# A change to a kernel

A Trainium2 kernel in raw Bass. Each change is traced through the code before it is run; then its result is given, and at the end why.

## The inputs

The reference program's inputs, by name, type and shape:

~~~text
r_bottom_output: float32 [512, 128]
ids: int32 [512, 26]
tbl_0: float32 [1000, 128]
tbl_1: float32 [125000, 128]
tbl_2: float32 [1250, 128]
tbl_3: float32 [1250, 128]
tbl_4: float32 [1250, 128]
tbl_5: float32 [1250, 128]
tbl_6: float32 [1000, 128]
tbl_7: float32 [1250, 128]
tbl_8: float32 [1250, 128]
tbl_9: float32 [1250, 128]
tbl_10: float32 [12500, 128]
tbl_11: float32 [1000, 128]
tbl_12: float32 [12500, 128]
tbl_13: float32 [1250, 128]
tbl_14: float32 [1000, 128]
tbl_15: float32 [1250, 128]
tbl_16: float32 [1000, 128]
tbl_17: float32 [12500, 128]
tbl_18: float32 [1000, 128]
tbl_19: float32 [1250, 128]
tbl_20: float32 [1000, 128]
tbl_21: float32 [12500, 128]
tbl_22: float32 [12500, 128]
tbl_23: float32 [1250, 128]
tbl_24: float32 [1000, 128]
tbl_25: float32 [12500, 128]
W_top1: float32 [479, 512]
b_top1: float32 [512]
W_top2: float32 [512, 256]
b_top2: float32 [256]
W_top3: float32 [256, 1]
~~~

## The kernel

This version passes the check below.

~~~python
from contextlib import ExitStack
import concourse.bass as bass
from concourse import mybir
F32 = mybir.dt.float32
F32R = mybir.dt.float32r
I32 = mybir.dt.int32
ALU = mybir.AluOpType
ACT = mybir.ActivationFunctionType
ROWS = [1000, 125000, 1250, 1250, 1250, 1250, 1000, 1250, 1250, 1250, 12500, 1000, 12500,
        1250, 1000, 1250, 1000, 12500, 1000, 1250, 1000, 12500, 12500, 1250, 1000, 12500]
TABLES = len(ROWS)
P = 128
Q = 32
NQ = P // Q
BATCH = 512
BLOCKS = BATCH // P
D = 128
FEATS = TABLES + 1
ONEHOT = [f for f in range(TABLES) if ROWS[f] == min(ROWS)][:8]
GATHERED = [f for f in range(TABLES) if f not in ONEHOT]
VCH = 8
VROWS = min(ROWS) // VCH
ORDER = [0] + [1 + f for f in ONEHOT] + [1 + f for f in GATHERED]
DENSE = 1 + len(ONEHOT)
ACT_CODES = 1
TPT = 4
WIDE = len(GATHERED) % TPT
TILES = len(GATHERED) // TPT
SPAN = P // TPT // NQ
SPANS = Q // SPAN
GATHERS = WIDE + SPANS * TILES
PART = {"a": range(0, TILES // 2), "b": range(TILES // 2, TILES)}
KPAIR = (FEATS - 1) // 2
PAIRS = FEATS * KPAIR
KS = [(1, 6), (6, 10), (10, 14)]
ZCH = 3
ZROWS = PAIRS // ZCH
H1, H2 = 512, 256
N1, N2 = H1 // P, H2 // P
BANK = 512
GPB = SPAN // 2
def pair_rows():
    rows = []
    for k in range(1, KPAIR + 1):
        for f in range(FEATS):
            a, b = sorted((ORDER[f], ORDER[(f + k) % FEATS]))
            rows.append(a * FEATS - a * (a + 1) // 2 + b - a - 1)
    return rows
def build(nc, ids_gather, row_base, ids_onehot, bottom, table_rows, onehot_tables, w1_pairs, w1_bottom, b1,
          w2, b2, w3, out):
    with ExitStack() as ctx:
        def sb(name, shape, dt=F32):
            return ctx.enter_context(nc.sbuf_tensor(name, shape, dt))
        def psum(name, shape):
            return ctx.enter_context(nc.psum_tensor(name, shape, F32))
        def sem(name):
            return ctx.enter_context(nc.semaphore(name))
        NK = len(ONEHOT)
        ids_g = sb("ids_g", [P, BLOCKS * GATHERS], I32)
        base_sb = sb("base_sb", [P, BLOCKS * GATHERS], I32)
        rows_g = sb("rows_g", [P, BLOCKS * GATHERS], I32)
        ids_o = sb("ids_o", [NK, BATCH], I32)
        bottom_sb = sb("bottom_sb", [P, BLOCKS, D])
        w1p_sb = sb("w1p_sb", [ZROWS, ZCH, H1])
        w1b_sb = sb("w1b_sb", [P, H1])
        w2_sb = sb("w2_sb", [P, N1, H2])
        w3_sb = sb("w3_sb", [P, N2])
        b1_sb = sb("b1_sb", [P, N1])
        b2_sb = sb("b2_sb", [P, N2])
        ident = sb("ident", [P, P])
        first_ids = sb("first_ids", [VROWS, BATCH], I32)
        ids_r = sb("ids_r", [NK, BATCH], F32R)
        pick = sb("pick", [NK, NK, VROWS], F32R)
        ids_all = sb("ids_all", [VROWS, NK, BATCH])
        table = sb("table", [VROWS, NK, VCH, D])
        row_i = sb("row_i", [VROWS, VCH], I32)
        row_of = sb("row_of", [VROWS, VCH])
        minus_row = sb("minus_row", [VROWS, VCH])
        distance = sb("distance", [VROWS, BATCH])
        high = [sb(f"high{i}", [VROWS, VCH, D], F32R) for i in range(2)]
        low = [sb(f"low{i}", [VROWS, VCH, D], F32R) for i in range(2)]
        onehot = [sb(f"onehot{i}", [VROWS, VCH, BATCH], F32R) for i in range(2)]
        denseT = sb("denseT", [P, DENSE, BATCH])
        emb = sb("emb", [P, GATHERS, D])
        featT = sb("featT", [P, Q, NQ, Q])
        gram = sb("gram", [P, Q, FEATS])
        gramT = sb("gramT", [P, FEATS + KPAIR, Q])
        pairs = sb("pairs", [P, PAIRS])
        pairsT = sb("pairsT", [ZROWS, ZCH, P])
        h1T = sb("h1T", [P, N1, P])
        h2T = sb("h2T", [P, N2, P])
        y_sb = sb("y_sb", [1, BATCH])
        psT = {"a": psum("psTa", [P, 4, P]), "b": psum("psTb", [P, 4, P])}
        psG = [psum(f"psG{i}", [P, 2, BANK]) for i in range(2)]
        psZ = psum("psZ", [P, 4, P])
        psM = psum("psM", [P, 4, P])
        ids_in = sem("ids_in")
        first_ids_in = sem("first_ids_in")
        onehot_ids_in = sem("onehot_ids_in")
        ids_r_ready = sem("ids_r_ready")
        pick_ready = sem("pick_ready")
        spread_done = sem("spread_done")
        spread_out = sem("spread_out")
        bottom_in = sem("bottom_in")
        weights_in = sem("weights_in")
        table_in = [sem(f"table_in{k}") for k in range(NK)]
        rows_ready = sem("rows_ready")
        ident_zero = sem("ident_zero")
        ident_ready = sem("ident_ready")
        iota_done = sem("iota_done")
        row_of_ready = sem("row_of_ready")
        pad_ready = sem("pad_ready")
        high_ready = sem("high_ready")
        low_ready = sem("low_ready")
        onehot_dve = sem("onehot_dve")
        onehot_act = sem("onehot_act")
        distance_ready = sem("distance_ready")
        lookup_done = sem("lookup_done")
        lookup_out = sem("lookup_out")
        bottomT_done = sem("bottomT_done")
        bottomT_ready = sem("bottomT_ready")
        gathered = [sem(f"gathered{k}") for k in range(GATHERS)]
        transposed = {g: sem(f"transposed_{g}") for g in PART}
        feat_in = {g: sem(f"feat_in_{g}") for g in PART}
        wide_transposed = sem("wide_transposed")
        wide_in = sem("wide_in")
        dense_in = sem("dense_in")
        gram_done = sem("gram_done")
        gram_act = sem("gram_act")
        gram_dve = sem("gram_dve")
        gramT_ready = sem("gramT_ready")
        pairs_act = sem("pairs_act")
        pairs_dve = sem("pairs_dve")
        pairsT_done = sem("pairsT_done")
        pairsT_act = sem("pairsT_act")
        pairsT_dve = sem("pairsT_dve")
        h1_done = sem("h1_done")
        h1_act = sem("h1_act")
        h1_dve = sem("h1_dve")
        h2_done = sem("h2_done")
        h2_ready = sem("h2_ready")
        y_done = sem("y_done")
        y_ready = sem("y_ready")
        out_written = sem("out_written")
        WEIGHT_DMAS = 6
        def spread_psum(k):
            return (psZ, psM)[k % 2][0:VROWS].rearrange("p a b -> p (a b)")
        def gram_block(span, j):
            return psG[span % 2][Q * j:Q * (j + 1), :, 0:GPB * NQ * FEATS].rearrange(
                "p b (i s) -> p b i s", i=GPB)[:, :, :, j * FEATS:(j + 1) * FEATS]
        def gram_to(span, j):
            return gram[Q * j:Q * (j + 1), span * SPAN:(span + 1) * SPAN, :].rearrange(
                "p (b i) g -> p b i g", b=2)
        def feat_to(span, part):
            lo = DENSE + WIDE + TPT * PART[part].start
            hi = DENSE + WIDE + TPT * PART[part].stop
            return featT[:, span * SPAN:(span + 1) * SPAN, :, lo:hi].rearrange("p i j f -> p (i j) f")
        def feat_from(part):
            return psT[part][:, 0:len(PART[part]), :].rearrange("p q (f s) -> p s (q f)", f=TPT)
        def dense_from(t, span):
            return denseT[:, :, bass.ts(t, P)].rearrange("p f (j i) -> p i j f", j=NQ)[
                :, span * SPAN:(span + 1) * SPAN]
        def band(k0, k1):
            return bass.AP(gramT, k0 * Q, [[(FEATS + KPAIR) * Q, P], [Q, k1 - k0], [Q + 1, FEATS]])
        def pairs_to(k0, k1):
            return pairs[:, (k0 - 1) * FEATS:(k1 - 1) * FEATS].rearrange("p (k f) -> p k f", f=FEATS)
        block = ctx.enter_context(nc.Block())
        @block.sync
        def _(sp):
            sp.dma_start(ids_g[:], ids_gather).then_inc(ids_in, 16)
            sp.dma_start(base_sb[:], row_base).then_inc(ids_in, 16)
            sp.dma_start(first_ids[:], ids_onehot[0:1, :].to_broadcast([VROWS, BATCH])).then_inc(first_ids_in, 16)
            sp.dma_start(ids_o[:], ids_onehot).then_inc(onehot_ids_in, 16)
            for k in range(NK):
                if k >= 2:
                    sp.wait_ge(high_ready, k - 1)
                sp.dma_start(table[:, k], onehot_tables[k].rearrange("(p c) d -> p c d", c=VCH))\
                    .then_inc(table_in[k], 16)
                if k == 1:
                    sp.dma_start(bottom_sb[:], bottom.rearrange("(t p) d -> p t d", p=P)).then_inc(bottom_in, 16)
            sp.wait_ge(high_ready, NK)
            sp.dma_start(w1b_sb[:], w1_bottom).then_inc(weights_in, 16)
            sp.dma_start(w1p_sb[:], w1_pairs.rearrange("(c p) n -> p c n", c=ZCH)).then_inc(weights_in, 16)
            sp.dma_start(w2_sb[:], w2.rearrange("(c p) n -> p c n", c=N1)).then_inc(weights_in, 16)
            sp.dma_start(b1_sb[:], b1).then_inc(weights_in, 16)
            sp.dma_start(b2_sb[:], b2).then_inc(weights_in, 16)
            sp.dma_start(w3_sb[:], w3).then_inc(weights_in, 16)
            sp.wait_ge(y_ready, BLOCKS)
            sp.dma_start(out, y_sb[:]).then_inc(out_written, 16)
            sp.wait_ge(out_written, 16)
        @block.gpsimd
        def _(pool):
            nc.gpsimd.iota(row_i[:], pattern=[[1, VCH]], base=0, channel_multiplier=VCH).then_inc(iota_done, 1)
            nc.gpsimd.memset(ident[:], 0.0).then_inc(ident_zero, 1)
            pool.wait_ge(ident_zero, 1)
            nc.gpsimd.affine_select(out=ident[:], in_=ident[:], compare_op=ALU.not_equal, fill=1.0, base=0,
                                    pattern=[[-1, P]], channel_multiplier=1).then_inc(ident_ready, 1)
            pool.wait_ge(rows_ready, 1)
            def gather(t, k):
                if t > 0:
                    pool.wait_ge(gathered[k], 16 * t)
                col = t * GATHERS + k
                nc.gpsimd.indirect_dma_start(
                    out=emb[:, k, :], out_offset=None, in_=table_rows[:],
                    in_offset=bass.IndirectOffsetOnAxis(ap=rows_g[:, col:col + 1], axis=0),
                ).then_inc(gathered[k], 16)
            for t in range(BLOCKS):
                if t > 0:
                    pool.wait_ge(wide_transposed, t)
                for k in range(WIDE):
                    gather(t, k)
                for s in range(SPANS):
                    for part in PART:
                        if t > 0:
                            pool.wait_ge(transposed[part], SPANS * (t - 1) + s + 1)
                        for q in PART[part]:
                            gather(t, WIDE + s * TILES + q)
        @block.tensor
        def _(pe):
            def lookup(k):
                if k >= 2:
                    pe.wait_ge(lookup_out, k - 1)
                pe.wait_ge(high_ready, k + 1)
                for c in range(VCH):
                    if c < VCH - ACT_CODES:
                        pe.wait_ge(onehot_dve, k * (VCH - ACT_CODES) + c + 1)
                    else:
                        pe.wait_ge(onehot_act, k * ACT_CODES + c - (VCH - ACT_CODES) + 1)
                    nc.tensor.matmul(psG[k % 2][:, 0, :], high[k % 2][:, c, :], onehot[k % 2][:, c, :],
                                     start=(c == 0), stop=False)
                pe.wait_ge(low_ready, k + 1)
                for c in range(VCH):
                    last = nc.tensor.matmul(psG[k % 2][:, 0, :], low[k % 2][:, c, :], onehot[k % 2][:, c, :],
                                            start=False, stop=(c == VCH - 1))
                last.then_inc(lookup_done, 1)
            def transposes(t, s, first=False):
                for part in PART:
                    if not first:
                        pe.wait_ge(feat_in[part], SPANS * t + s)
                    if part == "a" and (s == 1 or s == 0 and first):
                        pe.wait_ge(wide_in, t + 1)
                    for n, q in enumerate(PART[part]):
                        k = WIDE + s * TILES + q
                        pe.wait_ge(gathered[k], 16 * t + 16)
                        last = nc.tensor.transpose(psT[part][:, n, :], emb[:, k, :], ident[:])
                    last.then_inc(transposed[part], 1)
            def wide_transposes(t):
                if isinstance(t, int) and t == 0:
                    pe.wait_ge(bottomT_ready, 1)
                else:
                    pe.wait_ge(feat_in["a"], SPANS * t + 1)
                for k in range(WIDE):
                    pe.wait_ge(gathered[k], 16 * t + 16)
                    last = nc.tensor.transpose(psT["a"][:, k, :], emb[:, k, :], ident[:])
                last.then_inc(wide_transposed, 1)
            def gram_products(t, s):
                for part in PART:
                    pe.wait_ge(feat_in[part], SPANS * t + s + 1)
                pe.wait_ge(wide_in, t + 1)
                pe.wait_ge(dense_in, SPANS * t + s + 1)
                for n in range(SPAN):
                    i = s * SPAN + n
                    col = n % GPB * NQ * FEATS
                    last = nc.tensor.matmul(
                        psG[s % 2][:, n // GPB, col:col + NQ * FEATS],
                        featT[:, i, :, :], featT[:, i, :, 0:FEATS], start=True, stop=True)
                last.then_inc(gram_done, 1)
            def taken_out(spans):
                pe.wait_ge(gram_act, spans)
                pe.wait_ge(gram_dve, spans)
            def pair_transposes(b):
                for c in range(ZCH):
                    if c == 0:
                        pe.wait_ge(pairs_dve, 2 * b + 1)
                    elif c == 1:
                        pe.wait_ge(pairs_act, b + 1)
                    else:
                        pe.wait_ge(pairs_dve, 2 * b + 2)
                    dst = psM[0:ZROWS, 0, :] if c == 2 else psZ[0:ZROWS, c, :]
                    last = nc.tensor.transpose(dst, pairs[:, c * ZROWS:(c + 1) * ZROWS], ident[:])
                    if c > 0:
                        last.then_inc(pairsT_done, 1)
            def layer1_bottom(b, n):
                nc.tensor.matmul(psG[n // 2][:, n % 2, 0:P], w1b_sb[:, n * P:(n + 1) * P],
                                 denseT[:, 0, bass.ts(b, P)], start=True, stop=False)
            def layer1_pairs(b):
                pe.wait_ge(pairsT_dve, b + 1)
                pe.wait_ge(pairsT_act, b + 1)
                for n in range(N1):
                    for c in range(ZCH):
                        last = nc.tensor.matmul(psG[n // 2][:, n % 2, 0:P], w1p_sb[:, c, n * P:(n + 1) * P],
                                                pairsT[:, c, :], start=False, stop=(c == ZCH - 1))
                    last.then_inc(h1_done, 1)
            def layer2(b):
                for c in range(N1):
                    if c % 2 == 0:
                        pe.wait_ge(h1_act, 2 * b + c // 2 + 1)
                    else:
                        pe.wait_ge(h1_dve, 2 * b + c // 2 + 1)
                    for m in range(N2):
                        last = nc.tensor.matmul((psM if m == 0 else psZ)[:, 0, :], w2_sb[:, c, m * P:(m + 1) * P],
                                                h1T[:, c, :], start=(c == 0), stop=(c == N1 - 1))
                        if c == N1 - 1:
                            last.then_inc(h2_done, 1)
            def layer3(b):
                pe.wait_ge(h2_ready, b + 1)
                for c in range(N2):
                    last = nc.tensor.matmul(psM[0:1, 1, :], w3_sb[:, c:c + 1], h2T[:, c, :],
                                            start=(c == 0), stop=(c == N2 - 1))
                last.then_inc(y_done, 1)
            pe.wait_ge(ids_r_ready, 1)
            pe.wait_ge(pick_ready, 1)
            for k in range(1, NK):
                if k >= 3:
                    pe.wait_ge(spread_out, k - 2)
                nc.tensor.matmul(spread_psum(k), pick[:, k, :], ids_r[:], start=True, stop=True)\
                    .then_inc(spread_done, 1)
            for k in range(NK):
                lookup(k)
                if k == 0:
                    pe.wait_ge(bottom_in, 16)
                    pe.wait_ge(ident_ready, 1)
                    for b in range(BLOCKS):
                        last = nc.tensor.transpose(psT["b"][:, b, :], bottom_sb[:, b, :], ident[:])
                    last.then_inc(bottomT_done, 1)
                elif k == 1:
                    wide_transposes(0)
                    transposes(0, 0, first=True)
                elif k <= SPANS:
                    transposes(0, k - 1)
            pe.wait_ge(pad_ready, 1)
            pe.wait_ge(lookup_out, NK)
            gram_products(0, 0)
            gram_products(0, 1)
            taken_out(1)
            gram_products(0, 2)
            transposes(1, 0)
            taken_out(2)
            gram_products(0, 3)
            wide_transposes(1)
            transposes(1, 1)
            pe.wait_ge(weights_in, 16 * WEIGHT_DMAS)
            def block_steps(t, last):
                taken_out(SPANS * t - 1)
                gram_products(t, 0)
                pair_transposes(t - 1)
                taken_out(SPANS * t)
                gram_products(t, 1)
                transposes(t, 2)
                taken_out(SPANS * t + 2)
                for n in range(N1):
                    layer1_bottom(t - 1, n)
                layer1_pairs(t - 1)
                pe.wait_ge(h1_act, 2 * t - 1)
                pe.wait_ge(h1_dve, 2 * t - 1)
                gram_products(t, 2)
                transposes(t, 3)
                if not last:
                    transposes(t + 1, 0)
                pe.wait_ge(h1_act, 2 * t)
                pe.wait_ge(h1_dve, 2 * t)
                gram_products(t, 3)
                if not last:
                    wide_transposes(t + 1)
                layer2(t - 1)
                if not last:
                    transposes(t + 1, 1)
                layer3(t - 1)
            with nc.tensor.Fori(1, BLOCKS - 1) as t:
                block_steps(t, False)
            block_steps(BLOCKS - 1, True)
            last_block = BLOCKS - 1
            taken_out(SPANS * BLOCKS - 1)
            layer1_bottom(last_block, 0)
            layer1_bottom(last_block, 1)
            taken_out(SPANS * BLOCKS)
            layer1_bottom(last_block, 2)
            layer1_bottom(last_block, 3)
            pair_transposes(last_block)
            layer1_pairs(last_block)
            layer2(last_block)
            layer3(last_block)
        @block.scalar
        def _(act):
            def split_high(k):
                if k >= 2:
                    act.wait_ge(lookup_done, k - 1)
                act.wait_ge(table_in[k], 16)
                nc.scalar.activation(high[k % 2][:], table[:, k], ACT.Copy).then_inc(high_ready, 1)
            def lookup_to_sbuf(k):
                act.wait_ge(lookup_done, k + 1)
                nc.scalar.activation(denseT[:, 1 + k, :], psG[k % 2][:, 0, :], ACT.Copy).then_inc(lookup_out, 1)
            def encode(k):
                act.wait_ge(row_of_ready, 2)
                if k == 0:
                    act.wait_ge(first_ids_in, 16)
                else:
                    act.wait_ge(spread_out, k)
                source = first_ids[:] if k == 0 else ids_all[:, k, :]
                for n in range(ACT_CODES):
                    c = VCH - ACT_CODES + n
                    if k + n > 0:
                        act.wait_ge(onehot_act, k * ACT_CODES + n)
                    nc.scalar.activation(distance[:], source, ACT.Abs, bias=minus_row[:, c:c + 1])\
                        .then_inc(distance_ready, 1)
                    act.wait_ge(distance_ready, k * ACT_CODES + n + 1)
                    nc.scalar.activation(onehot[k % 2][:, c, :], distance[:], ACT.Relu, scale=-1.0, bias=1.0)\
                        .then_inc(onehot_act, 1)
            def fill_wide(t):
                act.wait_ge(wide_transposed, t + 1)
                nc.scalar.activation(
                    featT[:, :, :, DENSE:DENSE + WIDE].rearrange("p i j f -> p (i j) f"),
                    psT["a"][:, 0:WIDE, :].rearrange("p f s -> p s f"), ACT.Copy).then_inc(wide_in, 1)
            def fill_dense(t, s):
                nc.scalar.activation(featT[:, s * SPAN:(s + 1) * SPAN, :, 0:DENSE], dense_from(t, s), ACT.Copy)\
                    .then_inc(dense_in, 1)
            def fill_gathered(t, s, part):
                act.wait_ge(transposed[part], SPANS * t + s + 1)
                nc.scalar.activation(feat_to(s, part), feat_from(part), ACT.Copy).then_inc(feat_in[part], 1)
            def take_gram(t, s):
                act.wait_ge(gram_done, SPANS * t + s + 1)
                nc.scalar.activation(gram_to(s, 0), gram_block(s, 0), ACT.Copy)
                nc.scalar.activation(gram_to(s, 1), gram_block(s, 1), ACT.Copy).then_inc(gram_act, 1)
            def pick_pairs(b):
                act.wait_ge(gramT_ready, b + 1)
                nc.scalar.activation(pairs_to(*KS[1]), band(*KS[1]), ACT.Copy).then_inc(pairs_act, 1)
            def pairsT_to_sbuf(b):
                act.wait_ge(pairsT_done, 2 * b + 2)
                nc.scalar.activation(pairsT[:, 2, :], psM[0:ZROWS, 0, :], ACT.Copy).then_inc(pairsT_act, 1)
            def relu1(b):
                for n in range(0, N1, 2):
                    act.wait_ge(h1_done, N1 * b + n + 1)
                    nc.scalar.activation(h1T[:, n, :], psG[n // 2][:, n % 2, 0:P], ACT.Relu,
                                         bias=b1_sb[:, n:n + 1]).then_inc(h1_act, 1)
            def relu2(b):
                for m in range(N2):
                    act.wait_ge(h2_done, N2 * b + m + 1)
                    last = nc.scalar.activation(h2T[:, m, :], (psM if m == 0 else psZ)[:, 0, :], ACT.Relu,
                                                bias=b2_sb[:, m:m + 1])
                last.then_inc(h2_ready, 1)
            def y_to_sbuf(b):
                act.wait_ge(y_done, b + 1)
                nc.scalar.activation(y_sb[:, bass.ts(b, P)], psM[0:1, 1, :], ACT.Copy).then_inc(y_ready, 1)
            def spread_to_sbuf(k):
                act.wait_ge(spread_done, k)
                nc.scalar.activation(ids_all[:, k, :], spread_psum(k), ACT.Copy).then_inc(spread_out, 1)
            act.wait_ge(ident_ready, 1)
            nc.scalar.activation(pick[:], ident[0:NK, 0:NK].unsqueeze(2).to_broadcast([NK, NK, VROWS]), ACT.Copy)\
                .then_inc(pick_ready, 1)
            for k in range(1, 3):
                spread_to_sbuf(k)
            split_high(0)
            encode(0)
            for k in range(3, 5):
                spread_to_sbuf(k)
            split_high(1)
            encode(1)
            for k in range(5, NK):
                spread_to_sbuf(k)
            for k in range(NK):
                lookup_to_sbuf(k)
                if k + 2 < NK:
                    split_high(k + 2)
                    encode(k + 2)
                if k == 0:
                    act.wait_ge(bottomT_done, 1)
                    nc.scalar.activation(denseT[:, 0, :], psT["b"][:].rearrange("p b s -> p (b s)"), ACT.Copy)\
                        .then_inc(bottomT_ready, 1)
                elif k <= SPANS:
                    if k == 1:
                        fill_wide(0)
                    fill_gathered(0, k - 1, "a")
                    fill_gathered(0, k - 1, "b")
            act.wait_ge(lookup_out, NK)
            for s in range(SPANS):
                fill_dense(0, s)
            take_gram(0, 0)
            take_gram(0, 1)
            take_gram(0, 2)
            fill_dense(1, 0)
            fill_gathered(1, 0, "b")
            take_gram(0, 3)
            fill_wide(1)
            fill_dense(1, 1)
            fill_gathered(1, 1, "b")
            pick_pairs(0)
            act.wait_ge(weights_in, 16 * WEIGHT_DMAS)
            def block_steps(t, last):
                take_gram(t, 0)
                pairsT_to_sbuf(t - 1)
                take_gram(t, 1)
                fill_dense(t, 2)
                fill_gathered(t, 2, "b")
                relu1(t - 1)
                take_gram(t, 2)
                fill_dense(t, 3)
                fill_gathered(t, 3, "b")
                if not last:
                    fill_dense(t + 1, 0)
                    fill_gathered(t + 1, 0, "b")
                take_gram(t, 3)
                if not last:
                    fill_wide(t + 1)
                relu2(t - 1)
                if not last:
                    fill_dense(t + 1, 1)
                    fill_gathered(t + 1, 1, "b")
                y_to_sbuf(t - 1)
                pick_pairs(t)
            with nc.scalar.Fori(1, BLOCKS - 1) as t:
                block_steps(t, False)
            block_steps(BLOCKS - 1, True)
            last_block = BLOCKS - 1
            pairsT_to_sbuf(last_block)
            relu1(last_block)
            relu2(last_block)
            y_to_sbuf(last_block)
        @block.vector
        def _(dve):
            def encode(k):
                if k == 0:
                    dve.wait_ge(first_ids_in, 16)
                else:
                    dve.wait_ge(spread_out, k)
                if k >= 2:
                    dve.wait_ge(lookup_done, k - 1)
                source = first_ids[:] if k == 0 else ids_all[:, k, :]
                for c in range(VCH - ACT_CODES):
                    nc.vector.tensor_scalar(onehot[k % 2][:, c, :], source, row_of[:, c:c + 1], None,
                                            ALU.is_equal).then_inc(onehot_dve, 1)
            def split_low(k):
                dve.wait_ge(high_ready, k + 1)
                dve.wait_ge(table_in[k], 16)
                nc.vector.tensor_tensor(low[k % 2][:], table[:, k], high[k % 2][:].bitcast(F32), ALU.subtract)\
                    .then_inc(low_ready, 1)
            def fill_gathered(t, s, part):
                dve.wait_ge(transposed[part], SPANS * t + s + 1)
                nc.vector.tensor_copy(feat_to(s, part), feat_from(part)).then_inc(feat_in[part], 1)
            def take_gram(t, s):
                dve.wait_ge(gram_done, SPANS * t + s + 1)
                nc.vector.tensor_copy(gram_to(s, 2), gram_block(s, 2))
                nc.vector.tensor_copy(gram_to(s, 3), gram_block(s, 3)).then_inc(gram_dve, 1)
            def transpose_gram(b):
                dve.wait_ge(gram_act, SPANS * b + SPANS)
                dve.wait_ge(gram_dve, SPANS * b + SPANS)
                nc.vector.transpose(gramT[:, 0:FEATS, :], gram[:].rearrange("p i g -> p g i"))
                nc.vector.transpose(gramT[:, FEATS:, :], gram[:, :, 0:KPAIR].rearrange("p i g -> p g i"))\
                    .then_inc(gramT_ready, 1)
            def pick_pairs(b):
                dve.wait_ge(gramT_ready, b + 1)
                nc.vector.tensor_copy(pairs_to(*KS[0]), band(*KS[0])).then_inc(pairs_dve, 1)
                nc.vector.tensor_copy(pairs_to(*KS[2]), band(*KS[2])).then_inc(pairs_dve, 1)
            def pairsT_to_sbuf(b):
                dve.wait_ge(pairsT_done, 2 * b + 1)
                nc.vector.tensor_copy(pairsT[:, 0:2, :], psZ[0:ZROWS, 0:2, :]).then_inc(pairsT_dve, 1)
            def relu1(b):
                for n in range(1, N1, 2):
                    dve.wait_ge(h1_done, N1 * b + n + 1)
                    nc.vector.tensor_scalar(h1T[:, n, :], psG[n // 2][:, n % 2, 0:P], b1_sb[:, n:n + 1], 0.0,
                                            ALU.add, ALU.max).then_inc(h1_dve, 1)
            dve.wait_ge(iota_done, 1)
            nc.vector.tensor_copy(row_of[:], row_i[:]).then_inc(row_of_ready, 1)
            nc.vector.tensor_scalar(minus_row[:], row_i[:], -1.0, None, ALU.mult).then_inc(row_of_ready, 1)
            dve.wait_ge(row_of_ready, 2)
            dve.wait_ge(ids_in, 32)
            nc.vector.tensor_tensor(rows_g[:], ids_g[:], base_sb[:], ALU.add).then_inc(rows_ready, 1)
            dve.wait_ge(onehot_ids_in, 16)
            nc.vector.tensor_copy(ids_r[:], ids_o[:]).then_inc(ids_r_ready, 1)
            for k in range(NK):
                encode(k)
                split_low(k)
                if k == 0:
                    nc.vector.memset(featT[:, :, :, FEATS:Q], 0.0).then_inc(pad_ready, 1)
            take_gram(0, 0)
            take_gram(0, 1)
            take_gram(0, 2)
            fill_gathered(1, 0, "a")
            take_gram(0, 3)
            transpose_gram(0)
            pick_pairs(0)
            fill_gathered(1, 1, "a")
            dve.wait_ge(weights_in, 16 * WEIGHT_DMAS)
            def block_steps(t, last):
                take_gram(t, 0)
                pairsT_to_sbuf(t - 1)
                take_gram(t, 1)
                fill_gathered(t, 2, "a")
                relu1(t - 1)
                take_gram(t, 2)
                fill_gathered(t, 3, "a")
                if not last:
                    fill_gathered(t + 1, 0, "a")
                take_gram(t, 3)
                transpose_gram(t)
                pick_pairs(t)
                if not last:
                    fill_gathered(t + 1, 1, "a")
            with nc.vector.Fori(1, BLOCKS - 1) as t:
                block_steps(t, False)
            block_steps(BLOCKS - 1, True)
            last_block = BLOCKS - 1
            pairsT_to_sbuf(last_block)
            relu1(last_block)
def kernel(**inputs):
    import numpy as _np
    import concourse.bacc as _bacc
    from concourse import mybir as _mybir
    from concourse.bass_utils import run_bass_kernel_spmd as _run
    x = {name: _np.ascontiguousarray(a) for name, a in inputs.items()}
    ids, w1 = x["ids"], x["W_top1"]
    wide = ids[:, GATHERED[:WIDE]].reshape(BLOCKS, NQ, Q, WIDE).transpose(2, 1, 0, 3).reshape(P, BLOCKS, WIDE)
    tiles = ids[:, GATHERED[WIDE:]].reshape(BLOCKS, NQ, SPANS, SPAN, TILES, TPT).transpose(5, 3, 1, 0, 2, 4)
    starts = _np.cumsum([0] + [ROWS[f] for f in GATHERED])[:-1].astype(ids.dtype)
    wide_base = _np.broadcast_to(starts[:WIDE], wide.shape)
    tile_base = _np.broadcast_to(starts[WIDE:].reshape(TILES, TPT).T[:, None, None, None, None, :], tiles.shape)
    ids_gather, row_base = (_np.concatenate([w, n.reshape(P, BLOCKS, SPANS * TILES)], axis=2)
                            for w, n in ((wide, tiles), (wide_base, tile_base)))
    laid = {
        "ids_gather": ids_gather.reshape(P, -1),
        "row_base": row_base.reshape(P, -1),
        "ids_onehot": ids[:, ONEHOT].T,
        "bottom": x["r_bottom_output"],
        "table_rows": _np.concatenate([x[f"tbl_{f}"] for f in GATHERED]),
        "w1_pairs": w1[_np.array(pair_rows())],
        "w1_bottom": w1[PAIRS:],
        "b1": x["b_top1"].reshape(N1, P).T,
        "w2": x["W_top2"],
        "b2": x["b_top2"].reshape(N2, P).T,
        "w3": x["W_top3"].reshape(N2, P).T,
    }
    for f in ONEHOT:
        laid[f"table_{f}"] = x[f"tbl_{f}"]
    laid = {name: _np.ascontiguousarray(a) for name, a in laid.items()}
    nc = _bacc.Bacc("TRN2", target_bir_lowering=False, num_devices=1)
    aps = {name: nc.dram_tensor(name, a.shape, _mybir.dt.from_np(a.dtype), kind="ExternalInput").ap()
           for name, a in laid.items()}
    out = nc.dram_tensor("y", (1, BATCH), _mybir.dt.float32, kind="ExternalOutput").ap()
    build(nc, aps["ids_gather"], aps["row_base"], aps["ids_onehot"], aps["bottom"], aps["table_rows"],
          [aps[f"table_{f}"] for f in ONEHOT], aps["w1_pairs"], aps["w1_bottom"], aps["b1"], aps["w2"],
          aps["b2"], aps["w3"], out)
    r = _run(nc, [laid], core_ids=[0])
    return r.results[0]["y"].reshape(BATCH, 1)
~~~

## The check

Each version is built for the chip and then run in the instruction-level simulator with its race detector on. The run must end, and the outputs must be finite and agree with the reference within bounds. A version can fail by a data race, a semaphore race, a deadlock, NaN or inf, wrong values, a read of memory that it has not written, or a refusal by the build. The simulator fills memory that was never written with NaN and refuses most reads of bytes that still belong to an earlier tile.

## Change 1, to the kernel above

~~~diff
--- before.py
+++ after.py
@@ -16,15 +16,15 @@
 BLOCKS = BATCH // P
 D = 128
 FEATS = TABLES + 1
-ONEHOT = [f for f in range(TABLES) if ROWS[f] == min(ROWS)][:8]
+ONEHOT = [f for f in range(TABLES) if ROWS[f] == min(ROWS)][:6]
 GATHERED = [f for f in range(TABLES) if f not in ONEHOT]
 VCH = 8
 VROWS = min(ROWS) // VCH
 ORDER = [0] + [1 + f for f in ONEHOT] + [1 + f for f in GATHERED]
-DENSE = 1 + len(ONEHOT)
 ACT_CODES = 1
 TPT = 4
 WIDE = len(GATHERED) % TPT
+DENSE = 1 + len(ONEHOT) + WIDE
 TILES = len(GATHERED) // TPT
 SPAN = P // TPT // NQ
 SPANS = Q // SPAN
@@ -56,6 +56,7 @@
         def sem(name):
             return ctx.enter_context(nc.semaphore(name))
         NK = len(ONEHOT)
+        SPREAD_BANKS = 4
         ids_g = sb("ids_g", [P, BLOCKS * GATHERS], I32)
         base_sb = sb("base_sb", [P, BLOCKS * GATHERS], I32)
         rows_g = sb("rows_g", [P, BLOCKS * GATHERS], I32)
@@ -144,7 +145,8 @@
         out_written = sem("out_written")
         WEIGHT_DMAS = 6
         def spread_psum(k):
-            return (psZ, psM)[k % 2][0:VROWS].rearrange("p a b -> p (a b)")
+            return (psZ[0:VROWS].rearrange("p a b -> p (a b)"), psM[0:VROWS].rearrange("p a b -> p (a b)"),
+                    psG[0][0:VROWS, 1, :], psG[1][0:VROWS, 1, :])[k % SPREAD_BANKS]
         def gram_block(span, j):
             return psG[span % 2][Q * j:Q * (j + 1), :, 0:GPB * NQ * FEATS].rearrange(
                 "p b (i s) -> p b i s", i=GPB)[:, :, :, j * FEATS:(j + 1) * FEATS]
@@ -152,8 +154,8 @@
             return gram[Q * j:Q * (j + 1), span * SPAN:(span + 1) * SPAN, :].rearrange(
                 "p (b i) g -> p b i g", b=2)
         def feat_to(span, part):
-            lo = DENSE + WIDE + TPT * PART[part].start
-            hi = DENSE + WIDE + TPT * PART[part].stop
+            lo = DENSE + TPT * PART[part].start
+            hi = DENSE + TPT * PART[part].stop
             return featT[:, span * SPAN:(span + 1) * SPAN, :, lo:hi].rearrange("p i j f -> p (i j) f")
         def feat_from(part):
             return psT[part][:, 0:len(PART[part]), :].rearrange("p q (f s) -> p s (q f)", f=TPT)
@@ -205,7 +207,7 @@
                     in_offset=bass.IndirectOffsetOnAxis(ap=rows_g[:, col:col + 1], axis=0),
                 ).then_inc(gathered[k], 16)
             for t in range(BLOCKS):
-                if t > 0:
+                if t > 0 and WIDE:
                     pool.wait_ge(wide_transposed, t)
                 for k in range(WIDE):
                     gather(t, k)
@@ -237,17 +239,17 @@
                 for part in PART:
                     if not first:
                         pe.wait_ge(feat_in[part], SPANS * t + s)
-                    if part == "a" and (s == 1 or s == 0 and first):
+                    if part == "a" and s == (0 if first else 1) and WIDE:
                         pe.wait_ge(wide_in, t + 1)
                     for n, q in enumerate(PART[part]):
                         k = WIDE + s * TILES + q
                         pe.wait_ge(gathered[k], 16 * t + 16)
                         last = nc.tensor.transpose(psT[part][:, n, :], emb[:, k, :], ident[:])
                     last.then_inc(transposed[part], 1)
-            def wide_transposes(t):
-                if isinstance(t, int) and t == 0:
-                    pe.wait_ge(bottomT_ready, 1)
-                else:
+            def wide_transposes(t, first=False):
+                if not WIDE:
+                    return
+                if not first:
                     pe.wait_ge(feat_in["a"], SPANS * t + 1)
                 for k in range(WIDE):
                     pe.wait_ge(gathered[k], 16 * t + 16)
@@ -256,7 +258,6 @@
             def gram_products(t, s):
                 for part in PART:
                     pe.wait_ge(feat_in[part], SPANS * t + s + 1)
-                pe.wait_ge(wide_in, t + 1)
                 pe.wait_ge(dense_in, SPANS * t + s + 1)
                 for n in range(SPAN):
                     i = s * SPAN + n
@@ -283,10 +284,10 @@
             def layer1_bottom(b, n):
                 nc.tensor.matmul(psG[n // 2][:, n % 2, 0:P], w1b_sb[:, n * P:(n + 1) * P],
                                  denseT[:, 0, bass.ts(b, P)], start=True, stop=False)
-            def layer1_pairs(b):
+            def layer1_pairs(b, parts):
                 pe.wait_ge(pairsT_dve, b + 1)
                 pe.wait_ge(pairsT_act, b + 1)
-                for n in range(N1):
+                for n in parts:
                     for c in range(ZCH):
                         last = nc.tensor.matmul(psG[n // 2][:, n % 2, 0:P], w1p_sb[:, c, n * P:(n + 1) * P],
                                                 pairsT[:, c, :], start=False, stop=(c == ZCH - 1))
@@ -310,21 +311,26 @@
                 last.then_inc(y_done, 1)
             pe.wait_ge(ids_r_ready, 1)
             pe.wait_ge(pick_ready, 1)
-            for k in range(1, NK):
-                if k >= 3:
-                    pe.wait_ge(spread_out, k - 2)
+            def spread(k):
+                if k > SPREAD_BANKS:
+                    pe.wait_ge(spread_out, k - SPREAD_BANKS)
                 nc.tensor.matmul(spread_psum(k), pick[:, k, :], ids_r[:], start=True, stop=True)\
                     .then_inc(spread_done, 1)
+            for k in range(1, 1 + SPREAD_BANKS):
+                spread(k)
             for k in range(NK):
                 lookup(k)
                 if k == 0:
+                    for later in range(1 + SPREAD_BANKS, NK):
+                        spread(later)
                     pe.wait_ge(bottom_in, 16)
                     pe.wait_ge(ident_ready, 1)
                     for b in range(BLOCKS):
                         last = nc.tensor.transpose(psT["b"][:, b, :], bottom_sb[:, b, :], ident[:])
                     last.then_inc(bottomT_done, 1)
                 elif k == 1:
-                    wide_transposes(0)
+                    pe.wait_ge(bottomT_ready, 1)
+                    wide_transposes(0, first=True)
                     transposes(0, 0, first=True)
                 elif k <= SPANS:
                     transposes(0, k - 1)
@@ -335,9 +341,9 @@
             taken_out(1)
             gram_products(0, 2)
             transposes(1, 0)
+            wide_transposes(1)
             taken_out(2)
             gram_products(0, 3)
-            wide_transposes(1)
             transposes(1, 1)
             pe.wait_ge(weights_in, 16 * WEIGHT_DMAS)
             def block_steps(t, last):
@@ -347,21 +353,24 @@
                 taken_out(SPANS * t)
                 gram_products(t, 1)
                 transposes(t, 2)
-                taken_out(SPANS * t + 2)
-                for n in range(N1):
-                    layer1_bottom(t - 1, n)
-                layer1_pairs(t - 1)
+                for half in range(2):
+                    taken_out(SPANS * t + 1 + half)
+                    for n in (2 * half, 2 * half + 1):
+                        layer1_bottom(t - 1, n)
+                    layer1_pairs(t - 1, (2 * half, 2 * half + 1))
+                if not last:
+                    transposes(t, 3)
                 pe.wait_ge(h1_act, 2 * t - 1)
                 pe.wait_ge(h1_dve, 2 * t - 1)
                 gram_products(t, 2)
-                transposes(t, 3)
-                if not last:
+                if last:
+                    transposes(t, 3)
+                else:
                     transposes(t + 1, 0)
+                    wide_transposes(t + 1)
                 pe.wait_ge(h1_act, 2 * t)
                 pe.wait_ge(h1_dve, 2 * t)
                 gram_products(t, 3)
-                if not last:
-                    wide_transposes(t + 1)
                 layer2(t - 1)
                 if not last:
                     transposes(t + 1, 1)
@@ -377,7 +386,7 @@
             layer1_bottom(last_block, 2)
             layer1_bottom(last_block, 3)
             pair_transposes(last_block)
-            layer1_pairs(last_block)
+            layer1_pairs(last_block, range(N1))
             layer2(last_block)
             layer3(last_block)
         @block.scalar
@@ -407,11 +416,13 @@
                     nc.scalar.activation(onehot[k % 2][:, c, :], distance[:], ACT.Relu, scale=-1.0, bias=1.0)\
                         .then_inc(onehot_act, 1)
             def fill_wide(t):
-                act.wait_ge(wide_transposed, t + 1)
-                nc.scalar.activation(
-                    featT[:, :, :, DENSE:DENSE + WIDE].rearrange("p i j f -> p (i j) f"),
-                    psT["a"][:, 0:WIDE, :].rearrange("p f s -> p s f"), ACT.Copy).then_inc(wide_in, 1)
+                if WIDE:
+                    act.wait_ge(wide_transposed, t + 1)
+                    nc.scalar.activation(denseT[:, DENSE - WIDE:, bass.ts(t, P)], psT["a"][:, 0:WIDE, :], ACT.Copy)\
+                        .then_inc(wide_in, 1)
             def fill_dense(t, s):
+                if WIDE:
+                    act.wait_ge(wide_in, t + 1)
                 nc.scalar.activation(featT[:, s * SPAN:(s + 1) * SPAN, :, 0:DENSE], dense_from(t, s), ACT.Copy)\
                     .then_inc(dense_in, 1)
             def fill_gathered(t, s, part):
@@ -447,18 +458,19 @@
             act.wait_ge(ident_ready, 1)
             nc.scalar.activation(pick[:], ident[0:NK, 0:NK].unsqueeze(2).to_broadcast([NK, NK, VROWS]), ACT.Copy)\
                 .then_inc(pick_ready, 1)
-            for k in range(1, 3):
-                spread_to_sbuf(k)
+            spread_to_sbuf(1)
+            spread_to_sbuf(2)
             split_high(0)
             encode(0)
-            for k in range(3, 5):
-                spread_to_sbuf(k)
+            spread_to_sbuf(3)
             split_high(1)
             encode(1)
-            for k in range(5, NK):
-                spread_to_sbuf(k)
+            spread_to_sbuf(4)
             for k in range(NK):
                 lookup_to_sbuf(k)
+                if k == 0:
+                    for later in range(5, NK):
+                        spread_to_sbuf(later)
                 if k + 2 < NK:
                     split_high(k + 2)
                     encode(k + 2)
@@ -477,12 +489,12 @@
             take_gram(0, 0)
             take_gram(0, 1)
             take_gram(0, 2)
+            fill_gathered(1, 0, "b")
+            fill_wide(1)
             fill_dense(1, 0)
-            fill_gathered(1, 0, "b")
             take_gram(0, 3)
-            fill_wide(1)
+            fill_gathered(1, 1, "b")
             fill_dense(1, 1)
-            fill_gathered(1, 1, "b")
             pick_pairs(0)
             act.wait_ge(weights_in, 16 * WEIGHT_DMAS)
             def block_steps(t, last):
@@ -492,21 +504,23 @@
                 fill_dense(t, 2)
                 fill_gathered(t, 2, "b")
                 relu1(t - 1)
-                take_gram(t, 2)
                 fill_dense(t, 3)
-                fill_gathered(t, 3, "b")
-                if not last:
+                if last:
+                    take_gram(t, 2)
+                    fill_gathered(t, 3, "b")
+                else:
+                    fill_gathered(t, 3, "b")
+                    take_gram(t, 2)
+                    fill_gathered(t + 1, 0, "b")
+                    fill_wide(t + 1)
                     fill_dense(t + 1, 0)
-                    fill_gathered(t + 1, 0, "b")
                 take_gram(t, 3)
-                if not last:
-                    fill_wide(t + 1)
                 relu2(t - 1)
                 if not last:
+                    fill_gathered(t + 1, 1, "b")
                     fill_dense(t + 1, 1)
-                    fill_gathered(t + 1, 1, "b")
+                pick_pairs(t)
                 y_to_sbuf(t - 1)
-                pick_pairs(t)
             with nc.scalar.Fori(1, BLOCKS - 1) as t:
                 block_steps(t, False)
             block_steps(BLOCKS - 1, True)
@@ -586,9 +600,12 @@
                 take_gram(t, 1)
                 fill_gathered(t, 2, "a")
                 relu1(t - 1)
-                take_gram(t, 2)
-                fill_gathered(t, 3, "a")
-                if not last:
+                if last:
+                    take_gram(t, 2)
+                    fill_gathered(t, 3, "a")
+                else:
+                    fill_gathered(t, 3, "a")
+                    take_gram(t, 2)
                     fill_gathered(t + 1, 0, "a")
                 take_gram(t, 3)
                 transpose_gram(t)
@@ -608,7 +625,7 @@
     from concourse.bass_utils import run_bass_kernel_spmd as _run
     x = {name: _np.ascontiguousarray(a) for name, a in inputs.items()}
     ids, w1 = x["ids"], x["W_top1"]
-    wide = ids[:, GATHERED[:WIDE]].reshape(BLOCKS, NQ, Q, WIDE).transpose(2, 1, 0, 3).reshape(P, BLOCKS, WIDE)
+    wide = ids[:, GATHERED[:WIDE]].reshape(BLOCKS, P, WIDE).transpose(1, 0, 2)
     tiles = ids[:, GATHERED[WIDE:]].reshape(BLOCKS, NQ, SPANS, SPAN, TILES, TPT).transpose(5, 3, 1, 0, 2, 4)
     starts = _np.cumsum([0] + [ROWS[f] for f in GATHERED])[:-1].astype(ids.dtype)
     wide_base = _np.broadcast_to(starts[:WIDE], wide.shape)
~~~

### Trace

1. The hunks, in order.
 - Constants: `ONEHOT` is cut to 6, and `DENSE` now includes `WIDE`. This resizes `denseT`, `emb`, `table`, `pick` and the id buffers.
 - `SPREAD_BANKS = 4`: `spread_psum` adds bank 1 of `psG[0]` and of `psG[1]`.
 - `feat_to` starts at `DENSE`.
 - The Pool wait on `wide_transposed`, and the wide code on PE and ACT, are guarded by `WIDE`. `gram_products` loses its `wide_in` wait.
 - `layer1_pairs` takes `parts`, and `spread` is split around `lookup(0)`.
 - PE order: layer 1 goes by halves, and `transposes(t, 3)` and `wide_transposes` move.
 - ACT order: spreads, fills and `take_gram(t, 2)` move, and `pick_pairs(t)` now precedes `y_to_sbuf(t - 1)`.
 - DVE order: the fill of span 3 precedes `take_gram(t, 2)`.
 - Host: the `wide` layout.

2. Sizes. Eight tables have 1000 rows; the first six are kept, so `NK` = 6 and `GATHERED` holds 20. `WIDE` = 20 % 4 = 0, `TILES` = 5, `DENSE` = 7, SPAN = 8, SPANS = 4, `GATHERS` = 20. `PART` is a = 0..1 and b = 2..4. `feat_to` gives columns 7..15 for a and 15..27 for b, which ends at `FEATS` = 27, so the pad 27..32 meets it exactly. Part b uses 3 of the 4 slots of `psT["b"]`. `emb` grows by 1 KiB, while `denseT`, `ids_all` and `table` shrink by more.

3. Does `WIDE` = 0 make an empty operand? `wide_transposes` returns, `fill_wide` is guarded, and the Pool loop `range(WIDE)` is empty. On the host, `ids[:, []]` has shape (512, 0), reshapes to (4, 128, 0), and joins to 20 columns. `starts.reshape(5, 4)` fits. No zero-size access pattern is emitted. `denseT` rows 1..6 come from `lookup_to_sbuf(0..5)` and row 0 from the bottom copy, so `fill_dense` reads only written rows after `lookup_out` reaches 6.

4. Spread. k % 4 sends k = 1 to `psM`, 2 to `psG[0]` bank 1, 3 to `psG[1]` bank 1, 4 to `psZ`, 5 to `psM`. `spread(5)` waits `spread_out >= 1`, the ACT read of k = 1. `lookup` writes bank 0 of `psG`, a different bank.
 Could `gram_products(0, 0)` overwrite `psG[0]` bank 1 before it is read? PE's `lookup(2)` waits on `onehot_dve`, and DVE's `encode(2)` waited `spread_out >= 2`; `lookup(3)` covers k = 3 likewise. Ordered.

5. Startup deadlock. PE issues spreads 1..4, then `lookup(0)`, which needs ACT's `split_high(0)` and `encode(0)`; these follow spread copies 1 and 2. ACT's copy of 5 follows `lookup_to_sbuf(0)`, and PE issues `spread(5)` right after `lookup(0)`. `encode(5)` on both engines waits for 5, available by then. ACT's bottom copy at k = 0 needs only `lookup_done >= 1` and the bottom transposes. PE's `bottomT_ready` wait at k = 1 protects `psT["b"]`. No cycle.

6. Layer 1 by halves, t = 1. Half 0 writes `psG[0]` after `taken_out(5)`, which covers `take_gram(1, 0)`. Half 1 writes `psG[1]` after `taken_out(6)`, covering `take_gram(1, 1)`. Then `h1_act >= 1` and `h1_dve >= 1` (n = 0, 1) free `psG[0]` for `gram_products(1, 2)`; 2 and 2 free `psG[1]`. The banks agree.

7. Moved fills, t = 1. PE issues `transposes(1, 3)` before `gram_products(1, 2)`, needing `feat_in >= 7`, the fill of span 2. ACT and DVE do `fill_gathered(1, 3, ...)` before `take_gram(1, 2)`, matching PE; in the last block all three use the other order. The overwritten `featT` span 3 was read by `gram_products(0, 3)`, and `take_gram(0, 3)` waited for it. `fill_dense(2, 0)` follows `take_gram(1, 0)` likewise. These close.

8. The swap on ACT:
 `pick_pairs(t)`
 `y_to_sbuf(t - 1)`
 Previously `y_to_sbuf(t - 1)` came first, so `pairs_act` = t + 1 also told PE that the `y` read had finished. Which PE instruction relied on it? `pair_transposes(b)` at c = 2 writes `psM[0:ZROWS, 0, :]`, and `y_to_sbuf` reads `psM[0:1, 1, :]`. `psM` is [128, 4, 128] fp32, 2048 bytes: one bank. Columns 0..127 and 128..255 are disjoint, but partition 0 lies in quadrant 0 for both.

9. Does another wait still order them? Take t = 1 on ACT: `pick_pairs(1)` raises `pairs_act` to 2, then `y_to_sbuf(0)` reads `psM`. PE after `layer3(0)` enters t = 2:
 - `taken_out(7)`: raised by `take_gram(1, 2)`, before the `y` copy.
 - `gram_products(2, 0)`: `feat_in >= 9` and `dense_in >= 9`, raised by `fill_gathered(2, 0, ...)` and `fill_dense(2, 0)`, all before it.
 - `pair_transposes(1)`: `pairs_dve >= 3`, `pairs_act >= 2`, `pairs_dve >= 4`. DVE's `pick_pairs(1)` waits only on `gramT_ready`, and the ACT increment is the instruction before the `y` copy.
 `y_ready` is awaited only by the sync queue. Nothing between `y_to_sbuf(0)` and the c = 2 transpose orders them. `Fori` is per engine, and no barrier is printed.

10. Are they close in time? The ACT copy starts right after `pick_pairs(1)`, the event that releases PE's c = 1 transpose; c = 2 follows directly, once DVE's second pick is done. They fall in the same window. The Trainium skill's PSUM page says a TensorE write and a ScalarE access in one bank and quadrant at once collide even on disjoint columns, and that hardware does not arbitrate. The pattern repeats at t = 3 with `y_to_sbuf(1)`, and in the tail: `pick_pairs(3)`, `y_to_sbuf(2)` against `pair_transposes(3)`, where `taken_out(16)` is again an earlier ACT instruction. The first trip, `pair_transposes(0)`, has no earlier `y`.

11. Does the swap break anything else? `relu2(t)` overwrites `h2T` after `y_to_sbuf(t - 1)` waited `y_done`, still earlier in ACT order. `pick_pairs(t)` overwrites `pairs` after `pairsT_to_sbuf(t - 1)` saw `pairsT_done` = 2t. Both hold. The next `layer2(t)` needs `relu1(t)`, which follows the `y` copy on ACT. Only the pair transpose is exposed.

12. Weighing. Sizes, the empty wide group, the spread banks and the moved fills all close. One edge is lost: the c = 2 transpose into bank `psM` against the ACT read of `y` in the same bank and quadrant, first at t = 2. Values would probably survive by disjoint columns, so the forecast is a reported PSUM bank race. The remaining doubt is whether the detector counts disjoint columns of one bank.

Verdict before the run: it fails with a data race (chance of passing: 23 in 100).

### Result

The version failed with a data race.

~~~text
PsumBankConflict: PSUM bank conflict (core 0): PE WRITE(psM) and the earlier Activation READ(psM) both use PSUM bank 7, partitions 0-31, and nothing orders them: the earlier instruction is Activation instruction #79 and engine PE is only synchronized with Activation instructions through #78.
Prior Instruction I-1295 : ACT Activation out=[dt.float32@y_sb_set:R[Activation_tmp_1293][[512, 1], [1, 128]]] in=[dt.float32@psM_set+128:[[512, 1], [1, 128]], 0, 1, 0] func=ActivationFunctionType.Copy  update:S[y_ready]++1
Current Instruction I-745 :  PE Matmult wait:S[pairs_dve]>=R[PE_tmp_742] out=[dt.float32@psM_set:[[512, 117], [1, 128]]] in=[dt.float32@ident_set:[[128, 128], [1, 128]], dt.float32@pairs_set+234:[[351, 128], [1, 117]]] start_tensor_calc=True stop_tensor_calc=True is_transpose=True tile_size=(128, 128) tile_position=(0, 0)  update:S[pairsT_done]++1
~~~

## Trying a fix

Step 9 found it: I-745 is the c = 2 transpose into `psM`, I-1295 (`y_to_sbuf`) is Activation #79, and PE is synchronized only through #78. A wait on `y_ready` before that transpose supplies the missing edge and keeps `pick_pairs(t)` first.

~~~diff
--- before.py
+++ after.py
@@ -278,4 +278,5 @@
                     else:
                         pe.wait_ge(pairs_dve, 2 * b + 2)
+                        pe.wait_ge(y_ready, b)
                     dst = psM[0:ZROWS, 0, :] if c == 2 else psZ[0:ZROWS, c, :]
                     last = nc.tensor.transpose(dst, pairs[:, c * ZROWS:(c + 1) * ZROWS], ident[:])
~~~

`y_to_sbuf(b - 1)` raises `y_ready` to b, so the wait covers the read in the loop and in the tail; at b = 0 it asks for 0. It cannot deadlock: that copy needs `layer3(b - 1)`, earlier on PE. The next increment follows `layer3(b)`, after this wait, so the count is safe. The remaining risk is a later fault hidden by this stop, in the last block or the tail, whose orders agree across engines. Chance of passing: 92 in 100.

The patched version passed the check.

The run confirms that the one added wait is enough for the check; the patched version was not run on a chip. It cures the fault: for b ≥ 1 the c = 2 transpose waits for the copy of block b - 1, and at b = 0 there is none to wait for. It gives up the overlap of that transpose with the `y` copy and keeps ACT's new order. The same line serves the tail, so no other place needs mending.

## Why change 1 failed

The deciding rule is stated by the Trainium skill's PSUM page and applied by the message: accesses are kept apart by bank and quadrant, not by address. Before the change ACT's order and the wait on `pairs_act` together ordered the two accesses: the copy stood in front of the instruction that raised `pairs_act`, and PE's wait at c = 1 precedes c = 2.

A run on a chip could go wrong: that page says a TensorE write colliding with a ScalarE read raises `PSUM_COLLISION` and mostly spoils the read. Whether the two overlap on silicon was not tested.

The trace in hindsight. The forecast was right, by the cause the message reports. Steps 8 and 9 decided it: the removed order, then each PE wait at t = 2 checked against ACT's order.

Step 5 is false at "needs only `lookup_done >= 1` and the bottom transposes". At k = 0 the bottom copy also stands behind `spread_to_sbuf(5)`, which waits for `spread_done` 5, and behind `split_high(2)` and `encode(2)`, which wait for `table_in[2]` and `spread_out` 2. All of these are reachable, so its finding of no cycle stands.

Step 12's doubt is settled: disjoint columns of one bank and quadrant count. Its "Values would probably survive by disjoint columns" is not safe for a chip, where by that page disjoint columns collide too and colliding reads mostly get wrong data. The sites step 10 adds, t = 3 and the tail, lack the same edge; the patched version orders both, since its wait is inside `pair_transposes`.

To carry over. When two instructions on one engine are swapped and the later one carried the increment, list what other engines inferred about the earlier one from it. For PSUM, compare by bank and 32-partition quadrant, across the loop's back edge and in the tail.
